# Finer-grained start-up loads in the attention phase, and a full-size output buffer in the finish phase

A Trainium2 kernel in raw Bass, reviewed for correctness before it was run.

## The reference

~~~python
import numpy as np
import jax
import jax.numpy as jnp
def _softmax(x, axis=-1):
    return jax.nn.softmax(x, axis=axis)
def _gelu(x):
    return jax.nn.gelu(x, approximate=True)
def _silu(x):
    return jax.nn.silu(x)
def _sigmoid(x):
    return jax.nn.sigmoid(x)
def _layernorm(x, axis=-1, eps=1e-05):
    m = jnp.mean(x, axis=axis, keepdims=True)
    v = jnp.var(x, axis=axis, keepdims=True)
    return (x - m) / jnp.sqrt(v + eps)
def _scatter_add(tgt, idx, src, axis=0):
    return tgt.at[idx].add(src)
def _segment_sum(src, seg, n):
    return jax.ops.segment_sum(src, seg, n)
kernel_name = 'mk_decoder_postln_d1_seqx_r8_ac1edb'
def setup_inputs(seed: int=0):
    np.random.seed(seed)
    _w = jnp.asarray
    def _rec_inputs():
        import jax
        import jax.numpy as jnp
        _rk = jax.random.key(seed)
        x = 7.22e-05 + 1 * jax.random.normal(jax.random.fold_in(_rk, 1), (32, 128, 128), jnp.float32)
        _lenS = 128 - jax.random.randint(jax.random.fold_in(_rk, 7), (32,), 0, max(1, 128 // 4) + 1, jnp.int32)
        _lenS2 = 128 - jax.random.randint(jax.random.fold_in(_rk, 8), (32,), 0, max(1, 128 // 4) + 1, jnp.int32)
        _ctx_1024P = jax.random.normal(jax.random.fold_in(_rk, 11), (32, 16, 128), jnp.float32)
        _ctx_1024c = jax.random.dirichlet(jax.random.fold_in(_rk, 511), 0.3 * jnp.ones((16,), jnp.float32), (32, 128))
        _ctx_1024t = jnp.einsum('bsk,bkd->bsd', _ctx_1024c, _ctx_1024P)
        _ctx_1024t = _ctx_1024t * jax.lax.rsqrt(jnp.mean(jnp.square(_ctx_1024t)) + 1e-12) * 0.953939
        ctx_1024 = 4.13588e-05 + 0.999923 * (_ctx_1024t + 0.3 * jax.random.normal(jax.random.fold_in(_rk, 611), (32, 128, 128), jnp.float32))
        return (x, ctx_1024)
    x, ctx_1024 = _rec_inputs()
    def _L0_attn_setup():
        import jax, jax.numpy as jnp
        import numpy as np
        H, DK, DV, L = (16, 64, 64, 64)
        B, S, D = (4, 1024, 128)
        key = jax.random.key(seed)
        k = jax.random.split(key, 6)
        w = 0.02
        return {'x': jax.random.normal(k[0], (B, S, D), jnp.float32), 'Wq': jax.random.normal(k[1], (D, H * DK), jnp.float32) * w, 'Wk': jax.random.normal(k[2], (D, H * DK), jnp.float32) * w, 'Wv': jax.random.normal(k[3], (D, H * DV), jnp.float32) * w, 'Wo': jax.random.normal(k[4], (H * DV, D), jnp.float32) * w, 'betas': jax.random.normal(k[5], (1, H, 1, DV), jnp.float32)}
    _L0_attn_all = _L0_attn_setup()
    _L0_attn_in = {k: v for k, v in _L0_attn_all.items() if k in ('Wq', 'Wk', 'Wv', 'Wo', 'betas')}
    del _L0_attn_all
    def _L0_xattn_setup():
        import jax, jax.numpy as jnp
        import numpy as np
        EMBED_DIM = 128
        HEAD_DIM = 128
        GAMMA = 0.96875
        THETA = 10000.0
        SCALE_BASE = 512.0
        def _dup_interleave(x):
            return jnp.repeat(x, 2, axis=-1)
        def _rotate_half(x):
            x_even = x[..., ::2]
            x_odd = x[..., 1::2]
            return jnp.stack((-x_odd, x_even), axis=-1).reshape(x.shape)
        def _xpos(x, offset=0, inverse_scale=False):
            l = x.shape[-2]
            half = HEAD_DIM // 2
            scale_vec = (jnp.arange(0, HEAD_DIM, 2, dtype=jnp.float32) + 0.4 * HEAD_DIM) / (1.4 * HEAD_DIM)
            pos = jnp.arange(offset, offset + l, dtype=jnp.float32)
            scale = scale_vec[None, :] ** (pos / SCALE_BASE)[:, None]
            freqs = 1.0 / THETA ** (jnp.arange(half, dtype=jnp.float32) / half)
            sin_in = pos[:, None] * freqs[None, :]
            sin, cos = (jnp.sin(sin_in), jnp.cos(sin_in))
            if inverse_scale:
                scale = 1.0 / scale
            return x * _dup_interleave(cos * scale) + _rotate_half(x) * _dup_interleave(sin * scale)
        def _decay_mask(l, gamma):
            idx = jnp.arange(l, dtype=jnp.float32)
            diff = idx[:, None] - idx[None, :]
            return jnp.where(diff >= 0, gamma ** diff, 0.0)
        key = jax.random.key(seed)
        k1, k2, k3, k4, k5, k6 = jax.random.split(key, 6)
        B, L = (4, 256)
        s = 1.0 / np.sqrt(EMBED_DIM)
        return {'q': jax.random.normal(k1, (B, L, EMBED_DIM), dtype=jnp.float32), 'k': jax.random.normal(k2, (B, L, EMBED_DIM), dtype=jnp.float32), 'v': jax.random.normal(k3, (B, L, EMBED_DIM), dtype=jnp.float32), 'Wq': jax.random.normal(k4, (EMBED_DIM, HEAD_DIM), dtype=jnp.float32) * s, 'Wk': jax.random.normal(k5, (EMBED_DIM, HEAD_DIM), dtype=jnp.float32) * s, 'Wv': jax.random.normal(k6, (EMBED_DIM, HEAD_DIM), dtype=jnp.float32) * s}
    _L0_xattn_all = _L0_xattn_setup()
    _L0_xattn_in = {k: v for k, v in _L0_xattn_all.items() if k in ('Wq', 'Wk', 'Wv')}
    del _L0_xattn_all
    def _L0_ffn_setup():
        import jax, jax.numpy as jnp
        import numpy as np
        D_MODEL = 128
        D_HIDDEN = 512
        NUM_EXPERTS = 8
        B, T = (2, 256)
        key = jax.random.key(seed)
        ks = jax.random.split(key, 8)
        s = 0.02
        x = jax.random.normal(ks[0], (B, T, D_MODEL), dtype=jnp.float32)
        Wg = jax.random.normal(ks[1], (D_MODEL, NUM_EXPERTS), dtype=jnp.float32) * s
        bg = jnp.zeros((NUM_EXPERTS,), dtype=jnp.float32)
        W1 = jax.random.normal(ks[2], (NUM_EXPERTS, D_MODEL, D_HIDDEN), dtype=jnp.float32) * s
        b1 = jnp.zeros((NUM_EXPERTS, D_HIDDEN), dtype=jnp.float32)
        W2 = jax.random.normal(ks[3], (NUM_EXPERTS, D_HIDDEN, D_MODEL), dtype=jnp.float32) * s
        b2 = jnp.zeros((NUM_EXPERTS, D_MODEL), dtype=jnp.float32)
        return {'x': x, 'Wg': Wg, 'bg': bg, 'W1': W1, 'b1': b1, 'W2': W2, 'b2': b2}
    _L0_ffn_all = _L0_ffn_setup()
    _L0_ffn_in = {k: v for k, v in _L0_ffn_all.items() if k in ('Wg', 'bg', 'W1', 'b1', 'W2', 'b2')}
    del _L0_ffn_all
    return {'x': x, 'ctx_1024': ctx_1024, 'L0_attn_Wq': _L0_attn_in['Wq'], 'L0_attn_Wk': _L0_attn_in['Wk'], 'L0_attn_Wv': _L0_attn_in['Wv'], 'L0_attn_Wo': _L0_attn_in['Wo'], 'L0_attn_betas': _L0_attn_in['betas'], 'L0_xattn_Wq': _L0_xattn_in['Wq'], 'L0_xattn_Wk': _L0_xattn_in['Wk'], 'L0_xattn_Wv': _L0_xattn_in['Wv'], 'L0_ffn_Wg': _L0_ffn_in['Wg'], 'L0_ffn_bg': _L0_ffn_in['bg'], 'L0_ffn_W1': _L0_ffn_in['W1'], 'L0_ffn_b1': _L0_ffn_in['b1'], 'L0_ffn_W2': _L0_ffn_in['W2'], 'L0_ffn_b2': _L0_ffn_in['b2']}
def reference(x, ctx_1024, L0_attn_Wq, L0_attn_Wk, L0_attn_Wv, L0_attn_Wo, L0_attn_betas, L0_xattn_Wq, L0_xattn_Wk, L0_xattn_Wv, L0_ffn_Wg, L0_ffn_bg, L0_ffn_W1, L0_ffn_b1, L0_ffn_W2, L0_ffn_b2):
    import jax
    import jax.numpy as jnp
    def _L0_attn_ref(x, Wq, Wk, Wv, Wo, betas):
        import jax, jax.numpy as jnp
        import numpy as np
        H, DK, DV, L = (16, 64, 64, 64)
        B, S, D = (4, 1024, 128)
        Bx, Sx, Dx = x.shape
        n_seg = Sx // L
        xs = x.reshape(Bx, n_seg, L, Dx)
        def proj(W, dh):
            p = jnp.einsum('bnld,df->bnlf', xs, W)
            return p.reshape(Bx, n_seg, H, L, dh).transpose(1, 0, 2, 3, 4)
        q = proj(Wq, DK)
        k = proj(Wk, DK)
        v = proj(Wv, DV)
        gate = jax.nn.sigmoid(betas)
        scale = 1.0 / jnp.sqrt(jnp.float32(DK))
        def step(carry, qkv):
            mem, zc = carry
            qs, ks, vs = qkv
            sq = jax.nn.elu(qs) + 1.0
            mem = mem + jnp.einsum('bhsk,bhsv->bhkv', sq, vs)
            zc = zc + (jax.nn.elu(ks) + 1.0).sum(axis=-2, keepdims=True)
            scores = jnp.einsum('bhsk,bhtk->bhst', qs, ks) * scale
            att_dot = jnp.einsum('bhst,bhtv->bhsv', jax.nn.softmax(scores, axis=-1), vs)
            num = jnp.einsum('bhsk,bhkv->bhsv', sq, mem)
            den = sq.sum(axis=-1, keepdims=True) * zc
            att = gate * (num / den) + (1.0 - gate) * att_dot
            out_seg = att.reshape(Bx, L, H * DV) @ Wo
            return ((mem, zc), out_seg)
        mem0 = jnp.zeros((Bx, H, DK, DV), x.dtype)
        zc0 = jnp.zeros((Bx, H, 1, DK), x.dtype)
        _, outs = jax.lax.scan(step, (mem0, zc0), (q, k, v))
        return outs.transpose(1, 0, 2, 3).reshape(Bx, Sx, Dx)
    def _L0_xattn_ref(q, k, v, Wq, Wk, Wv):
        import jax, jax.numpy as jnp
        import numpy as np
        EMBED_DIM = 128
        HEAD_DIM = 128
        GAMMA = 0.96875
        THETA = 10000.0
        SCALE_BASE = 512.0
        def _dup_interleave(x):
            return jnp.repeat(x, 2, axis=-1)
        def _rotate_half(x):
            x_even = x[..., ::2]
            x_odd = x[..., 1::2]
            return jnp.stack((-x_odd, x_even), axis=-1).reshape(x.shape)
        def _xpos(x, offset=0, inverse_scale=False):
            l = x.shape[-2]
            half = HEAD_DIM // 2
            scale_vec = (jnp.arange(0, HEAD_DIM, 2, dtype=jnp.float32) + 0.4 * HEAD_DIM) / (1.4 * HEAD_DIM)
            pos = jnp.arange(offset, offset + l, dtype=jnp.float32)
            scale = scale_vec[None, :] ** (pos / SCALE_BASE)[:, None]
            freqs = 1.0 / THETA ** (jnp.arange(half, dtype=jnp.float32) / half)
            sin_in = pos[:, None] * freqs[None, :]
            sin, cos = (jnp.sin(sin_in), jnp.cos(sin_in))
            if inverse_scale:
                scale = 1.0 / scale
            return x * _dup_interleave(cos * scale) + _rotate_half(x) * _dup_interleave(sin * scale)
        def _decay_mask(l, gamma):
            idx = jnp.arange(l, dtype=jnp.float32)
            diff = idx[:, None] - idx[None, :]
            return jnp.where(diff >= 0, gamma ** diff, 0.0)
        qh = _xpos(q @ Wq, offset=0, inverse_scale=False)
        kh = _xpos(k @ Wk, offset=0, inverse_scale=True)
        vh = v @ Wv
        L = qh.shape[-2]
        mask = _decay_mask(L, GAMMA)
        scores = jnp.einsum('bld,bmd->blm', qh, kh) * mask[None, :, :]
        return scores @ vh
    def _L0_ffn_ref(x, Wg, bg, W1, b1, W2, b2):
        import jax, jax.numpy as jnp
        import numpy as np
        D_MODEL = 128
        D_HIDDEN = 512
        NUM_EXPERTS = 8
        B, T = (2, 256)
        gate_logits = jnp.einsum('btd,de->bte', x, Wg) + bg
        gate_scores = jax.nn.softmax(gate_logits, axis=-1)
        top1_idx = jnp.argmax(gate_scores, axis=-1)
        top1_mask = jax.nn.one_hot(top1_idx, NUM_EXPERTS, dtype=x.dtype)
        top1_weight = jnp.sum(gate_scores * top1_mask, axis=-1, keepdims=True)
        h = jax.nn.silu(jnp.einsum('btd,edh->bteh', x, W1) + b1)
        o = jnp.einsum('bteh,ehd->bted', h, W2) + b2
        y = jnp.sum(o * top1_mask[..., None], axis=2) * top1_weight
        return y
    x = _layernorm(x + _L0_attn_ref(x, L0_attn_Wq, L0_attn_Wk, L0_attn_Wv, L0_attn_Wo, L0_attn_betas), axis=-1)
    x = _layernorm(x + _L0_xattn_ref(x, ctx_1024, ctx_1024, L0_xattn_Wq, L0_xattn_Wk, L0_xattn_Wv), axis=-1)
    x = _layernorm(x + _L0_ffn_ref(x, L0_ffn_Wg, L0_ffn_bg, L0_ffn_W1, L0_ffn_b1, L0_ffn_W2, L0_ffn_b2), axis=-1)
    return x
_drawn_inputs = setup_inputs
def setup_inputs(seed=0):
    import zlib
    import numpy as np
    out = dict(_drawn_inputs(seed))
    spreads = {'L0_ffn_bg': (0.0, 0.665), 'L0_ffn_b1': (0.0, 0.8), 'L0_ffn_b2': (0.0, 0.458)}
    factors = {'L0_attn_Wq': 8.0,
     'L0_attn_Wk': 8.0,
     'L0_attn_Wv': 2.817,
     'L0_attn_Wo': 2.798,
     'L0_attn_betas': 8.0,
     'L0_ffn_Wg': 3.047,
     'L0_ffn_W1': 6.127,
     'L0_ffn_W2': 5.623}
    for name, (base, spread) in spreads.items():
        noise = np.random.default_rng([zlib.crc32(name.encode()), seed]).standard_normal(out[name].shape)
        drawn = base * np.exp(spread * noise) if base else spread * noise
        out[name] = jnp.asarray(drawn.astype(out[name].dtype))
    for name, factor in factors.items():
        out[name] = (out[name] * factor).astype(out[name].dtype)
    return out
~~~

## The kernel before

This version passed the check below.

Parts that the change does not touch are left out, as marked.

~~~python
from contextlib import ExitStack
import numpy as np
import concourse.bass as bass
from concourse import mybir
F32 = mybir.dt.float32
U32 = mybir.dt.uint32
ALU = mybir.AluOpType
ACT = mybir.ActivationFunctionType
X = mybir.AxisListType.X
P = 128
B = 32
D = 128
H = 16
SEG = 2
L = 64
DK = 64
C = 16
J = L // H
HF = C * DK
BANK = 512
EPS = 1e-5
SM_SCALE = 1.0 / np.sqrt(DK)
E = 8
HID = 512
FT = HID // P
G = 4
NG = B // G
NT = B + E - 1
def shape_constants():
    ident = np.eye(P, dtype=np.float32)
    tok = np.arange(P)
    head, seg = (tok % L) // J, tok // L
# ... lines 33 to 48 left out
    def row(values):
        return np.tile(np.asarray(values, np.float32).reshape(1, -1), (P, 1))
# ... lines 51 to 57 left out
    spare_row = P * B + tok[:, None] + P * np.arange(NT)[None, :]
    cols = [ident, both, first] + tabs + [decay, iota, below, ones, upto, tile_at, full, token_row, spare_row]
    return np.ascontiguousarray(np.concatenate(cols, axis=1).astype(np.float32))
CONST_AT = {}
_at = 0
for _n, _w in (("ident", P), ("both", P), ("first", P), ("qcos", P), ("qsin", P), ("kcos", P), ("ksin", P),
               ("decay", P), ("iota", E), ("below", P), ("ones", P), ("upto", E * E),
               ("tile_at", NT), ("full", B), ("token_row", B), ("spare_row", NT)):
    CONST_AT[_n] = (_at, _at + _w)
    _at += _w
NCONST = _at
# ... lines 69 to 83 left out
def norm_dve(dve, stats, n, ready, sq_ready):
    mean, var, rstd, tmp = (n[k][:, :] for k in ("mean", "var", "rstd", "tmp"))
    def col(c):
        return stats[:, :, c:c + 1].rearrange("p b o -> p (b o)")
    dve.tensor_tensor(mean, col(1), col(4), ALU.add)
    dve.tensor_tensor(tmp, col(1), col(4), ALU.subtract)
    dve.tensor_tensor(var, col(2), col(5), ALU.add).then_inc(ready, 1)
    dve.wait_ge(ready, 1)
    dve.tensor_scalar(mean, mean, 0.5, None, ALU.mult)
    dve.tensor_scalar(var, var, 1.0 / D, EPS, ALU.mult, ALU.add)
    dve.scalar_tensor_tensor(rstd, tmp, 0.25, tmp, ALU.mult, ALU.mult).then_inc(ready, 1)
    dve.wait_ge(ready, 2)
    dve.tensor_tensor(var, var, rstd, ALU.add).then_inc(ready, 1)
    dve.wait_ge(sq_ready, 1)
    dve.reciprocal(rstd, n["dev"][:, :]).then_inc(ready, 1)
    dve.wait_ge(ready, 4)
    dve.tensor_tensor(tmp, rstd, rstd, ALU.mult).then_inc(ready, 1)
    dve.wait_ge(ready, 5)
    dve.tensor_tensor(tmp, tmp, var, ALU.mult).then_inc(ready, 1)
    dve.wait_ge(ready, 6)
    dve.tensor_scalar(tmp, tmp, -0.5, 1.5, ALU.mult, ALU.add).then_inc(ready, 1)
    dve.wait_ge(ready, 7)
    dve.tensor_tensor(rstd, rstd, tmp, ALU.mult).then_inc(ready, 1)
    dve.wait_ge(ready, 8)
def attention_phase(nc, consts, const, r_all, stats, x, Wq, Wk, Wv, Wo, betas, scratch_qv, scratch_z):
    with ExitStack() as ctx:
        def sb(name, shape):
            return ctx.enter_context(nc.sbuf_tensor(name, shape, F32))
        def sem(name):
            return ctx.enter_context(nc.semaphore(name))
        def cst(name):
            return const[:, CONST_AT[name][0]:CONST_AT[name][1]]
        w_k, w_q, w_v = sb("w_k", [P, HF]), sb("w_q", [P, HF]), sb("w_v", [P, HF])
        w_o = sb("w_o", [P, C // 2, D])
        xT = sb("xT", [P, B + 1, P])
        x_cur = [sb(f"x_cur{i}", [P, P]) for i in range(2)]
# ... lines 120 to 129 left out
        kT = sb("kT", [DK, P, C])
        s_max = sb("s_max", [P, H])
        s_exp = sb("s_exp", [P, H, L])
        row_sum = sb("row_sum", [P, H])
        row_rec = sb("row_rec", [P, H])
        sq_sum = sb("sq_sum", [P, H])
        sq_rec = sb("sq_rec", [P, H])
        ps = sb("ps", [P, H, 2 * DK])
        psT = sb("psT", [P, H, P])
        pos_qv = [sb(f"pos_qv{i}", [P, H, 2 * DK]) for i in range(2)]
        lhs = sb("lhs", [P, SEG, H, DK])
        attT = sb("attT", [P, C // 2, P])
        banks = [ctx.enter_context(nc.psum_tensor(f"bank{i}", [P, BANK], F32)) for i in range(8)]
        proj_bank, turn_bank, score_bank, mix_bank = banks[0:2], banks[2:4], banks[4:6], banks[6:8]
        qk_bank = turn_bank + score_bank
        loaded = sem("loaded")
        beta_loaded = sem("beta_loaded")
        xt_ready, xt_evac = sem("xt_ready"), sem("xt_evac")
        tanh_ready, gate_ready = sem("tanh_ready"), sem("gate_ready")
        x_pad, x_staged = sem("x_pad"), sem("x_staged")
        k_proj, q_proj, v_proj = sem("k_proj"), sem("q_proj"), sem("v_proj")
        k_evac, q_evac, v_evac = sem("k_evac"), sem("q_evac"), sem("v_evac")
        exp_cut, sk_ready, sq_ready, k_summed = sem("exp_cut"), sem("sk_ready"), sem("sq_ready"), sem("k_summed")
        zc_ready, z_rec, z_ready = sem("zc_ready"), sem("z_rec"), sem("z_ready")
        stored_qv, stored_z, z_loaded = sem("stored_qv"), sem("stored_z"), sem("z_loaded")
        qv_loaded = [sem(f"qv_loaded{i}") for i in range(2)]
        v_ready = sem("v_ready")
        turned, qT_evac = sem("turned"), sem("qT_evac")
        kT_early, kT_late = sem("kT_early"), sem("kT_late")
        scored, maxed, shifted, exped = sem("scored"), sem("maxed"), sem("shifted"), sem("exped")
        row_summed, row_inv, p_ready = sem("row_summed"), sem("row_inv"), sem("p_ready")
        sq_summed, sq_inv, sqn_ready = sem("sq_summed"), sem("sq_inv"), sem("sqn_ready")
        ps_turned, psT_evac = sem("ps_turned"), sem("psT_evac")
        mem_ready, mem_evac = sem("mem_ready"), sem("mem_evac")
        att_ready, att_evac = sem("att_ready"), sem("att_evac")
        out_ready, res_ready = sem("out_ready"), sem("res_ready")
        NLOAD = 6
        block = ctx.enter_context(nc.Block())
        @block.sync
        def _(sp):
            sp.dma_start(r_all[:, :, :], x.rearrange("b p d -> p b d")).then_inc(loaded, 16)
            sp.dma_start(const[:, :], consts).then_inc(loaded, 16)
            sp.dma_start(w_k[:, :], Wk).then_inc(loaded, 16)
            sp.dma_start(w_q[:, :], Wq).then_inc(loaded, 16)
            sp.dma_start(w_v[:, :], Wv).then_inc(loaded, 16)
            sp.dma_start(w_o[:, :, :], Wo.rearrange("(c p) m -> p c m", p=P)).then_inc(loaded, 16)
            def step(half, p, one, two):
                if not one:
                    return
                t = 2 * half + p
                sp.wait_ge(v_evac, t + 1)
                sp.wait_ge(sq_ready, t + 1)
                sp.dma_start(scratch_qv[bass.ds(t, 1)].rearrange("o p c e -> (o p) c e"), qv_out[:, :, :]).then_inc(stored_qv, 16)
                sp.wait_ge(stored_qv, 16 * (t + 1))
                for n in range(SEG):
                    src = scratch_qv[bass.ds(t, 1), n * L:(n + 1) * L]
                    sp.dma_start(pos_qv[p][n * L:(n + 1) * L, :, :],
                                 src.rearrange("o (h j) c e -> (o j c) h e", j=J)).then_inc(qv_loaded[p], 16)
                sp.wait_ge(z_ready, t + 1)
                sp.dma_start(scratch_z[bass.ds(t, 1)].rearrange("o h n v -> (o h) n v"), zg[0:L:J, :, :]).then_inc(stored_z, 16)
                if two:
# ... lines 191 to 195 left out
        def _(pool):
# ... lines 197 to 206 left out
            stage_x(0, 0)
            pool.wait_ge(gate_ready, 2)
            def step(half, p, one, two):
                t = 2 * half + p
                if one:
                    stage_x(t + 1, 1 - p)
                if two:
# ... lines 214 to 223 left out
                    for n in range(SEG):
                        s = slice(n * L, (n + 1) * L)
                        pool.tensor_tensor(lhs[0:L, n, :, :], pos_qv[q][s, :, DK:], ungate[s, :, :], ALU.mult).then_inc(v_ready, 1)
                        pool.wait_ge(v_ready, 2 * u + n + 1)
                if one:
                    for hh in range(2):
                        pool.wait_ge(row_inv, 2 * t + hh + 1)
                        if hh == 0 and not is_step(t, 0):
                            pool.wait_ge(ps_turned, 4 * t)
                        s = slice(8 * hh, 8 * hh + 8)
                        pool.tensor_tensor(ps[:, s, 0:DK], s_exp[:, s, :],
                                           row_rec[:, s].unsqueeze(2).to_broadcast([P, 8, L]), ALU.mult).then_inc(p_ready, 1)
            run_steps(pool, step, B)
        @block.tensor
        def _(pe):
            pe.wait_ge(loaded, 16 * NLOAD)
            for g in range(B // 4):
                for i in range(4):
                    last = pe.transpose(banks[g][:, i * P:(i + 1) * P], r_all[:, 4 * g + i, :], cst("ident"))
                last.then_inc(xt_ready, 1)
            def attend(w, f):
                n, hh = f // 2, f % 2
                if f == 0:
                    pe.wait_ge(v_ready, 2 * w + 2)
                    pe.wait_ge(psT_evac, 4 * w + 4)
                    pe.wait_ge(mem_evac, 4 * w + 4)
                if f >= 2:
                    pe.wait_ge(att_evac, 4 * w + f - 1)
                for i in range(8):
                    h = 8 * hh + i
                    last = pe.matmul(mix_bank[f % 2][0:DK, i * L:(i + 1) * L], lhs[:, n, h, :],
                                     psT[:, h, n * L:(n + 1) * L], start=True, stop=True)
                last.then_inc(att_ready, 1)
            def output(w):
                pe.wait_ge(att_evac, 4 * w + 4)
                for c in range(C // 2):
                    last = pe.matmul(proj_bank[1][:, 0:D], attT[:, c, :], w_o[:, c, :], start=(c == 0), stop=(c == C // 2 - 1))
                last.then_inc(out_ready, 1)
            def step(half, p, one, two):
# ... lines 263 to 270 left out
                def turn_qk(f):
# ... lines 272 to 275 left out
                    for i in range(4):
                        last = pe.transpose(qk_bank[f][:, i * P:(i + 1) * P], qk_tok[:, 4 * f + i, :], cst("ident"))
                    last.then_inc(turned, 1)
                def turn_ps(f):
# ... lines 280 to 290 left out
                    for i in range(4):
                        last = pe.transpose(turn_bank[f % 2][:, i * P:(i + 1) * P], ps[:, 4 * f + i, :], cst("ident"))
                    last.then_inc(ps_turned, 1)
                def remember(f):
# ... lines 295 to 313 left out
                        pe.wait_ge(kT_late, 2 * t + 2)
                    for i in range(8):
                        if i == 0:
                            tok = J * 8 * hh
                            pe.matmul(score_bank[hh][:, 0:L], qT[:, tok:tok + 2 * J, :], kT[:, tok:tok + J, :],
                                      start=True, stop=True)
                        for n in range(1 if i == 0 else 0, SEG):
                            tok = n * L + J * (8 * hh + i)
                            last = pe.matmul(score_bank[hh][n * L:(n + 1) * L, i * L:(i + 1) * L],
                                             qT[:, tok:tok + J, :], kT[:, tok:tok + J, :], start=True, stop=True)
                    last.then_inc(scored, 1)
                if one:
                    pe.wait_ge(x_staged, t + 1)
                    if not is_step(t, 0):
                        pe.wait_ge(z_rec, t)
                    project(proj_bank, w_k, 0, k_proj)
                    if not is_step(t, 0):
                        pe.wait_ge(v_evac, t)
                    project(proj_bank, w_k, 1, k_proj)
                if three:
                    attend(t - 2, 0)
                for hh in range(2):
                    if one:
                        if is_step(t, 1):
                            pe.wait_ge(qT_evac, hh + 1)
                            pe.wait_ge(kT_early, hh + 1)
                        elif not is_step(t, 0):
                            pe.wait_ge(psT_evac, 4 * t - 5 + hh)
                        project(turn_bank, w_q, hh, q_proj)
                    if three:
                        attend(t - 2, 1 + hh)
                for hh in range(2):
                    if one:
                        pe.wait_ge(k_evac, 2 * t + hh + 1)
                        project(proj_bank, w_v, hh, v_proj)
                    if three and hh == 0:
                        attend(t - 2, 3)
                if one:
                    for f in range(4):
                        turn_qk(f)
                if three:
                    if one:
                        pe.wait_ge(v_evac, t + 1)
                    else:
                        pe.wait_ge(res_ready, t - 2)
                    output(t - 2)
                if one:
                    pe.wait_ge(k_summed, t + 1)
                    pe.wait_ge(v_evac, t + 1)
                    pe.matmul(proj_bank[0][:, 0:DK], cst("both"), k_sum[:, :], start=True, stop=True)
                    pe.matmul(proj_bank[0][:, DK:2 * DK], cst("first"), k_sum[:, :], start=True, stop=True).then_inc(zc_ready, 1)
                if two:
                    turn_ps(0)
                    turn_ps(1)
                    remember(0)
                    remember(1)
                    turn_ps(2)
                    turn_ps(3)
                if one:
                    score(0)
                if two:
                    remember(2)
                    remember(3)
# ... lines 377 to 384 left out
        def _(act):
# ... lines 386 to 399 left out
            def step(half, p, one, two):
# ... lines 401 to 403 left out
                def evac_qk(slot, hh):
                    proj, evac = ((q_proj, q_evac), (k_proj, k_evac))[slot]
                    bank = (turn_bank, proj_bank)[slot][hh][:, :].rearrange("p (c k) -> p c k", c=8)
                    s = slice(slot * DK, (slot + 1) * DK)
                    c = slice(8 * hh, 8 * hh + 8)
                    act.wait_ge(proj, 2 * t + hh + 1)
                    if hh == 0 and slot == 1 and not is_step(t, 0):
# ... lines 411 to 455 left out
                if one:
                    for hh in range(2):
                        act.wait_ge(shifted, 2 * t + hh + 1)
                        s = slice(8 * hh, 8 * hh + 8)
                        act.activation(s_exp[:, s, :], s_exp[:, s, :], ACT.Exp, scale=float(SM_SCALE)).then_inc(exped, 1)
            run_steps(act, step, B)
            act.wait_ge(out_ready, B - 1)
            for f in range(4):
                evac_att(B - 1, f)
        @block.vector
        def _(dve):
            dve.wait_ge(tanh_ready, 2)
            dve.tensor_scalar(ungate[:, :, :], ungate[:, :, :], -0.5, 0.5, ALU.mult, ALU.add).then_inc(gate_ready, 1)
            dve.tensor_scalar(gate[:, :], gate[:, :], 0.5, 0.5, ALU.mult, ALU.add).then_inc(gate_ready, 1)
            dve.wait_ge(gate_ready, 2)
            def residual(b):
                dve.wait_ge(out_ready, b + 1)
                rb = r_all[:, bass.ds(b, 1), :].rearrange("p o d -> p (o d)")
                dve.tensor_tensor(rb, proj_bank[1][:, 0:D], rb, ALU.add).then_inc(res_ready, 1)
                dve.wait_ge(res_ready, b + 1)
                dve.wait_ge(loaded, 16 * NLOAD)
                dve.bn_stats(stats[:, bass.ds(b, 1), :].rearrange("p o d -> p (o d)"), rb)
            def step(half, p, one, two):
                t = 2 * half + p
                u = t - 1
                q = 1 - p
                hq = half if p == 1 else half - 1
                def evac_k(f):
                    dve.wait_ge(turned, 4 * t + f + 1)
                    if f == 0 and not is_step(t, 0):
                        dve.wait_ge(scored, 2 * t)
                    dve.tensor_copy(kT[:, :, 4 * f:4 * f + 4],
                                    qk_bank[f][DK:, :].rearrange("p (c s) -> p s c", c=4)).then_inc(kT_early, 1)
                def evac_memory(f):
                    dve.wait_ge(mem_ready, 4 * u + f + 1)
                    if f == 0:
# ... lines 492 to 494 left out
                    for n in range(SEG):
                        s = slice(4 * f, 4 * f + 4)
                        bank = mix_bank[f % 2][DK:, :].rearrange("p (h n k) -> p h n k", n=SEG, h=4)
                        last = dve.tensor_tensor(lhs[DK:, 1 - n, s, :], bank[:, :, n, :], zg_all[L:, s, n, :], ALU.mult)
# ... lines 499 to 545 left out
                if one:
                    for hh in range(2):
                        s = slice(8 * hh, 8 * hh + 8)
                        bank = score_bank[hh][:, :].rearrange("p (h t) -> p h t", h=8)
                        dve.wait_ge(scored, 2 * t + hh + 1)
# ... lines 551 to 556 left out
                    for hh in range(2):
                        s = slice(8 * hh, 8 * hh + 8)
                        dve.wait_ge(exped, 2 * t + hh + 1)
                        dve.tensor_reduce(row_sum[:, s], s_exp[:, s, :], X, ALU.add).then_inc(row_summed, 1)
# ... lines 561 to 564 left out
def retention_phase(nc, const, r_all, stats, ctx_in, Wq, Wk, Wv, preload, sorted_x):
    with ExitStack() as ctx:
        def sb(name, shape):
            return ctx.enter_context(nc.sbuf_tensor(name, shape, F32))
        def sem(name):
            return ctx.enter_context(nc.semaphore(name))
        def cst(name):
            return const[:, CONST_AT[name][0]:CONST_AT[name][1]]
        def four(ap):
            return ap.unsqueeze(1).to_broadcast([P, G, P])
        wq, wk, wv = sb("r_wq", [P, D]), sb("r_wk", [P, D]), sb("r_wv", [P, D])
        wq_rot, wk_rot = sb("wq_rot", [P, D]), sb("wk_rot", [P, D])
        norm = {n: sb("r_" + n, [P, B]) for n in ("mean", "var", "dev", "rstd", "tmp")}
        x1 = [sb(f"x1_{i}", [P, G, D]) for i in range(2)]
        cx = [sb(f"cx_{i}", [P, G, D]) for i in range(2)]
# ... lines 580 to 587 left out
        bank = {n: ctx.enter_context(nc.psum_tensor(f"r_{n}", [P, BANK], F32)) for n in names}
# ... lines 589 to 601 left out
        def _(sp):
            sp.dma_start(wq[:, :], Wq).then_inc(w_loaded, 16)
            sp.dma_start(wk[:, :], Wk).then_inc(w_loaded, 16)
            sp.dma_start(wv[:, :], Wv).then_inc(w_loaded, 16)
            def step(half, p, one, two):
                t = 2 * half + p
                if one:
                    if not is_step(t, 0, 1):
                        sp.wait_ge(cx_turned, t - 1)
                    sp.dma_start(cx[p][:, :, :], ctx_in[bass.ds(G * t, G)].rearrange("b p d -> p b d")).then_inc(cx_loaded[p], 16)
            run_steps(sp, step, NG)
            for target, source in preload:
                sp.dma_start(target, source).then_inc(preloaded, 16)
# ... lines 615 to 618 left out
        def _(pool):
# ... lines 620 to 622 left out
            def step(half, p, one, two):
                t = 2 * half + p
                if one:
                    pool.wait_ge(x1_ready, t + 1)
                    pool.tensor_copy(r_all[:, bass.ds(G * t, G), :], x1[p][:, :, :]).then_inc(x1_kept, 1)
                    pool.wait_ge(scaled, 4 * t + 2)
                    if not is_step(t, 0, 1):
# ... lines 630 to 632 left out
                    pool.tensor_tensor(kh[p][:, :, :], k_cos[:, :, :], k_sin[:, :, :], ALU.add).then_inc(kh_ready, 1)
            run_steps(pool, step, NG)
        @block.tensor
        def _(pe):
            def step(half, p, one, two):
# ... lines 638 to 641 left out
                if one:
# ... lines 643 to 645 left out
                    for i in range(G):
                        last = pe.transpose(bank["cxt"][:, i * P:(i + 1) * P], cx[p][:, i, :], cst("ident"))
                    last.then_inc(cx_turned, 1)
                    pe.wait_ge(x1_ready, t + 1)
                    if not is_step(t, 0):
                        pe.wait_ge(v_evac, t)
                    for i in range(G):
                        last = pe.transpose(bank["x1t"][:, i * P:(i + 1) * P], x1[p][:, i, :], cst("ident"))
                    last.then_inc(x1_turned, 1)
                if two:
# ... lines 656 to 677 left out
                if two:
# ... lines 679 to 684 left out
                    last.then_inc(out_done, 1)
            run_steps(pe, step, NG)
        @block.scalar
        def _(act):
            norm_act(act, norm, dev_in, dev_out)
            def step(half, p, one, two):
                t = 2 * half + p
                if one:
# ... lines 693 to 701 left out
                    act.activation(vh[p][:, :, :], bank["x1t"][:, :].rearrange("p (g t) -> p g t", g=G), ACT.Copy).then_inc(v_evac, 1)
            run_steps(act, step, NG)
        @block.vector
        def _(dve):
            norm_dve(dve, stats, norm, dev_in, dev_out)
            dve.wait_ge(w_loaded, 48)
            for w, rot in ((wq, wq_rot), (wk, wk_rot)):
# ... lines 709 to 752 left out
def gate_phase(nc, const, r_all, x2_row, stats, top, tile_expert, biases, Wg, bg, b1, sorted_x):
    with ExitStack() as ctx:
        def sb(name, shape):
            return ctx.enter_context(nc.sbuf_tensor(name, shape, F32))
        def sem(name):
            return ctx.enter_context(nc.semaphore(name))
# ... lines 759 to 772 left out
        place = ctx.enter_context(nc.sbuf_tensor("place", [P, B], U32))
        b1_bank = ctx.enter_context(nc.psum_tensor("b1_bank", [P, BANK], F32))
        rank_bank = ctx.enter_context(nc.psum_tensor("rank_bank", [P, 2, B, E], F32))
        turn = [ctx.enter_context(nc.psum_tensor(f"g_turn{i}", [P, BANK], F32)) for i in range(2)]
        logit_bank = [ctx.enter_context(nc.psum_tensor(f"g_logit{i}", [P, BANK], F32)) for i in range(2)]
# ... lines 778 to 790 left out
        def _(pe):
            pe.wait_ge(w_loaded, 48)
            pe.transpose(b1_bank[:, 0:E * FT], b1_rows[:, :], cst("ident")[0:E * FT, 0:E * FT]).then_inc(b1_turned, 1)
            def step(half, p, one, two):
                t = 2 * half + p
# ... lines 796 to 830 left out
        def _(pool):
# ... lines 832 to 837 left out
            pool.tensor_copy(x2_row[:, :, D:].rearrange("p b o -> p (b o)"), cst("token_row")).then_inc(x2_kept, 1)
            pool.wait_ge(x2_kept, NG + 1)
            pool.wait_ge(placed, 1)
            for b in range(B):
# ... lines 842 to 845 left out
        def _(dve):
# ... lines 847 to 854 left out
            def step(half, p, one, two):
                t = 2 * half + p
                if one:
# ... lines 858 to 860 left out
                    for i in range(G):
                        b = G * t + i
                        last = dve.tensor_scalar(x2[p][:, i, :], r_all[:, bass.ds(b, 1), :].rearrange("p o d -> p (o d)"),
                                                 norm["mean"][:, bass.ds(b, 1)], norm["rstd"][:, bass.ds(b, 1)], ALU.subtract, ALU.mult)
                    last.then_inc(x2_ready, 1)
                if not is_step(t, 0, 1):
                    add_bias(t - 2, p)
            run_steps(dve, step, NG)
            add_bias(NG - 1, (NG - 1) % 2)
            def bc(t):
                return t[:, :].unsqueeze(2).to_broadcast([P, B, E])
            iota = cst("iota").unsqueeze(1).to_broadcast([P, B, E])
            dve.wait_ge(logit_ready, NG)
            dve.tensor_reduce(top[:, :], logits[:, :, :], X, ALU.max).then_inc(done, 1)
            dve.wait_ge(done, 1)
# ... lines 876 to 934 left out
def expert_phase(nc, const, w1, w2, biases, tile_expert, sorted_x, y_rows):
    with ExitStack() as ctx:
        def sb(name, shape):
            return ctx.enter_context(nc.sbuf_tensor(name, shape, F32))
        def sem(name):
            return ctx.enter_context(nc.semaphore(name))
        def two(name, shape):
            return [sb(f"{name}{i}", shape) for i in range(2)]
        def banks(name):
            return [ctx.enter_context(nc.psum_tensor(f"{name}{i}", [P, BANK], F32)) for i in range(2)]
        ident = const[:, CONST_AT["ident"][0]:CONST_AT["ident"][1]]
        xs = sb("xs", [P, NT + 1, D + 1])
        x_cur, xT, w1_cur, b_cur = two("e_x", [P, D]), two("e_xT", [P, P]), two("w1_cur", [P, HID]), two("b_cur", [P, FT + D])
        hT, y = two("hT", [P, FT, P]), two("y", [P, D])
        row = [ctx.enter_context(nc.sbuf_tensor(f"row{i}", [P, 1], U32)) for i in range(2)]
        turn_bank, y_bank = banks("e_turn"), banks("y_bank")
        h_bank = [banks("h_bank_a"), banks("h_bank_b")]
        cuts = (0, 3, 12, 24, NT)
        x_loaded = [sem(f"xs_loaded{i}") for i in range(len(cuts) - 1)]
        pad_done, x_staged, turned, xT_evac = sem("pad_done"), sem("e_x_staged"), sem("e_turned"), sem("e_xT_evac")
        b_staged = sem("b_staged")
        w1_staged, hid, hid_done = sem("w1_staged"), sem("hid"), sem("hid_done")
        y_done, y_added, row_ready = sem("y_done"), sem("y_added"), sem("row_ready")
        stored = [sem(f"y_stored{i}") for i in range(2)]
        block = ctx.enter_context(nc.Block())
        def expert_of(eng, t):
            return eng.value_load(tile_expert[0:1, bass.ds(t, 1)], min_val=0, max_val=E - 1)
        @block.sync
        def _(sp):
            rows = sorted_x.rearrange("(t p) d -> p t d", p=P)
            for i, ready in enumerate(x_loaded):
                a, z = cuts[i], cuts[i + 1]
                sp.dma_start(xs[:, a:z, :], rows[:, a:z, :]).then_inc(ready, 16)
        @block.gpsimd
        def _(pool):
# ... lines 970 to 976 left out
            stage_b(1, 1)
            for ready in x_loaded:
                pool.wait_ge(ready, 16)
            def step(half, p, one, two):
                t = 2 * half + p
                if two:
                    u, q = t - 1, 1 - p
                    if not is_step(t, 1, 2):
                        pool.wait_ge(stored[q], 16 * (half if p == 1 else half - 1))
                    pool.tensor_copy(row[q][:, :], xs[:, bass.ds(u, 1), D:].rearrange("p o d -> p (o d)")).then_inc(row_ready, 1)
                    pool.wait_ge(row_ready, u + 1)
# ... lines 988 to 991 left out
                    pool.indirect_dma_start(y_rows, bass.IndirectOffsetOnAxis(ap=row[q][:, :], axis=0),
                                            y[q][:, :], None).then_inc(stored[q], 16)
            run_steps(pool, step, NT, peeled=2)
            pool.wait_ge(stored[0], 16 * ((NT + 1) // 2))
            pool.wait_ge(stored[1], 16 * (NT // 2))
        @block.tensor
        def _(pe):
            def turn(t, p):
                pe.wait_ge(x_staged, t + 1)
                if not is_step(t, 0, 1):
                    pe.wait_ge(xT_evac, t - 1)
                pe.transpose(turn_bank[p][:, 0:P], x_cur[p][:, :], ident).then_inc(turned, 1)
            turn(0, 0)
            def step(half, p, one, two):
# ... lines 1006 to 1030 left out
        def _(act):
            def stage_x(t, p):
# ... lines 1033 to 1035 left out
                act.activation(x_cur[p][:, :], xs[:, bass.ds(t, 1), 0:D].rearrange("p o d -> p (o d)"), ACT.Copy).then_inc(x_staged, 1)
            act.wait_ge(x_loaded[0], 16)
            stage_x(0, 0)
            stage_x(1, 1)
            act.wait_ge(pad_done, 1)
            for ready in x_loaded[1:]:
                act.wait_ge(ready, 16)
            def step(half, p, one, two):
# ... lines 1044 to 1059 left out
        def _(dve):
# ... lines 1061 to 1070 left out
            def step(half, p, one, two):
# ... lines 1072 to 1079 left out
                if two:
                    dve.wait_ge(y_done, u + 1)
                    if not is_step(t, 1, 2):
                        dve.wait_ge(stored[q], 16 * (half if p == 1 else half - 1))
                    dve.tensor_tensor(y[q][:, :], y_bank[q][:, 0:D], b_cur[q][:, FT:],
                                      ALU.add).then_inc(y_added, 1)
            run_steps(dve, step, NT, peeled=2)
def finish_phase(nc, r_all, x2_row, stats, top, y_rows, out):
    with ExitStack() as ctx:
        def sb(name, shape):
            return ctx.enter_context(nc.sbuf_tensor(name, shape, F32))
        def sem(name):
            return ctx.enter_context(nc.semaphore(name))
        y_tok = sb("y_tok", [P, B, D])
        norm = {n: sb("o_" + n, [P, B]) for n in ("mean", "var", "dev", "rstd", "tmp")}
        o = [sb(f"o_{i}", [P, G, D]) for i in range(2)]
        y_loaded = [sem(f"y_loaded{g}") for g in range(NG)]
        added, stats_done, dev_in, dev_out, o_ready = sem("f_added"), sem("f_stats"), sem("f_dev_in"), sem("f_dev_out"), sem("o_ready")
        stored = [sem(f"o_stored{i}") for i in range(2)]
        block = ctx.enter_context(nc.Block())
        @block.sync
        def _(sp):
            for g in range(NG):
                b = G * g
                sp.dma_start(y_tok[:, b:b + G, :], y_rows[b * P:(b + G) * P, :].rearrange("(b p) d -> p b d", p=P)).then_inc(y_loaded[g], 16)
            for g in range(NG):
                sp.wait_ge(o_ready, g + 1)
                sp.dma_start(out[G * g:G * g + G].rearrange("b p d -> p b d"), o[g % 2][:, :, :]).then_inc(stored[g % 2], 16)
            for i in range(2):
                sp.wait_ge(stored[i], 16 * NG // 2)
        @block.scalar
        def _(act):
            norm_act(act, norm, dev_in, dev_out)
        @block.vector
        def _(dve):
            for g in range(NG):
                dve.wait_ge(y_loaded[g], 16)
                for b in range(G * g, G * g + G):
                    last = dve.scalar_tensor_tensor(r_all[:, b, :], y_tok[:, b, :], top[:, b:b + 1], x2_row[:, b, 0:D], ALU.mult, ALU.add)
                last.then_inc(added, 1)
                dve.wait_ge(added, g + 1)
                for b in range(G * g, G * g + G):
                    last = dve.bn_stats(stats[:, b, :], r_all[:, b, :])
                last.then_inc(stats_done, 1)
            dve.wait_ge(stats_done, NG)
            norm_dve(dve, stats, norm, dev_in, dev_out)
            for g in range(NG):
                if g >= 2:
                    dve.wait_ge(stored[g % 2], 16 * (g // 2))
                for i in range(G):
                    b = G * g + i
                    last = dve.tensor_scalar(o[g % 2][:, i, :], r_all[:, b, :], norm["mean"][:, b:b + 1], norm["rstd"][:, b:b + 1],
                                             ALU.subtract, ALU.mult)
                last.then_inc(o_ready, 1)
def build(nc, x, context, Wq, Wk, Wv, Wo, betas, xWq, xWk, xWv, Wg, bg, W1, b1, W2, b2, consts, out):
    with ExitStack() as ctx:
        const = ctx.enter_context(nc.sbuf_tensor("const", [P, NCONST], F32))
        r_all = ctx.enter_context(nc.sbuf_tensor("r_all", [P, B, D], F32))
        stats = ctx.enter_context(nc.sbuf_tensor("stats", [P, B, 6], F32))
        scratch_qv = nc.dram_tensor("scratch_qv", (B, P, C, 2 * DK), F32, kind="Internal").ap()
        scratch_z = nc.dram_tensor("scratch_z", (B, H, 2, DK), F32, kind="Internal").ap()
        sorted_x = nc.dram_tensor("sorted_x", (NT * P, D + 1), F32, kind="Internal").ap()
        y_rows = nc.dram_tensor("y_rows", ((B + NT) * P, D), F32, kind="Internal").ap()
        attention_phase(nc, consts, const, r_all, stats, x, Wq, Wk, Wv, Wo, betas, scratch_qv, scratch_z)
        w1 = ctx.enter_context(nc.sbuf_tensor("w1", [P, E, HID], F32))
        w2 = ctx.enter_context(nc.sbuf_tensor("w2", [P, E, FT, D], F32))
        biases = ctx.enter_context(nc.sbuf_tensor("biases", [P, E, FT + D], F32))
        top = ctx.enter_context(nc.sbuf_tensor("top", [P, B], F32))
        tile_expert = ctx.enter_context(nc.sbuf_tensor("tile_expert", [P, NT], U32))
        preload = ((w1[:, :, :], W1.rearrange("e d h -> d e h")),
                   (w2[:, :, :, :], W2.rearrange("e (f p) d -> p e f d", p=P)),
                   (biases[:, :, FT:], b2.rearrange("(o e) d -> o e d", o=1).to_broadcast([P, E, D])))
        retention_phase(nc, const, r_all, stats, context, xWq, xWk, xWv, preload, sorted_x)
        x2_row = ctx.enter_context(nc.sbuf_tensor("x2_row", [P, B, D + 1], F32))
        gate_phase(nc, const, r_all, x2_row, stats, top, tile_expert, biases, Wg, bg, b1, sorted_x)
        expert_phase(nc, const, w1, w2, biases, tile_expert, sorted_x, y_rows)
        finish_phase(nc, r_all, x2_row, stats, top, y_rows, out)
_NAMES = ["x", "ctx_1024", "L0_attn_Wq", "L0_attn_Wk", "L0_attn_Wv", "L0_attn_Wo", "L0_attn_betas",
          "L0_xattn_Wq", "L0_xattn_Wk", "L0_xattn_Wv", "L0_ffn_Wg", "L0_ffn_bg", "L0_ffn_W1", "L0_ffn_b1",
          "L0_ffn_W2", "L0_ffn_b2"]
def kernel(**inputs):
# ... lines 1161 to 1166 left out
    for name in _NAMES:
        a = _np.ascontiguousarray(inputs[name])
        arrays[f"in_{name}_dram"] = a
        args.append(nc.dram_tensor(f"in_{name}_dram", a.shape, _mybir.dt.from_np(a.dtype), kind="ExternalInput").ap())
    a = shape_constants()
    arrays["in_consts_dram"] = a
    args.append(nc.dram_tensor("in_consts_dram", a.shape, _mybir.dt.from_np(a.dtype), kind="ExternalInput").ap())
    args.append(nc.dram_tensor("out_0_dram", (B, P, D), F32, kind="ExternalOutput").ap())
# ... lines 1175 to 1178 left out
~~~

## The change

The start of the attention phase waited for six DMAs under one semaphore before the first transpose could run. The change loads the identity first, splits x into four pieces, and gives each weight and the remaining constants a semaphore of their own, so TensorE waits for each operand but `w_o` only where it first needs it. In the finish phase the two rotating output tiles become one buffer for all 32 sequences, so VectorE no longer waits for output stores, and a single semaphore counts those stores.

~~~diff
--- before.py
+++ after.py
@@ -141,9 +141,12 @@
         attT = sb("attT", [P, C // 2, P])
         banks = [ctx.enter_context(nc.psum_tensor(f"bank{i}", [P, BANK], F32)) for i in range(8)]
         proj_bank, turn_bank, score_bank, mix_bank = banks[0:2], banks[2:4], banks[4:6], banks[6:8]
         qk_bank = turn_bank + score_bank
-        loaded = sem("loaded")
+        XL = 4
+        x_loaded = [sem(f"x_loaded{i}") for i in range(XL)]
+        ident_loaded, const_loaded = sem("ident_loaded"), sem("const_loaded")
+        wk_loaded, wq_loaded, wv_loaded, wo_loaded = (sem(n) for n in ("wk_loaded", "wq_loaded", "wv_loaded", "wo_loaded"))
         beta_loaded = sem("beta_loaded")
         xt_ready, xt_evac = sem("xt_ready"), sem("xt_evac")
         tanh_ready, gate_ready = sem("tanh_ready"), sem("gate_ready")
         x_pad, x_staged = sem("x_pad"), sem("x_staged")
@@ -162,18 +165,22 @@
         ps_turned, psT_evac = sem("ps_turned"), sem("psT_evac")
         mem_ready, mem_evac = sem("mem_ready"), sem("mem_evac")
         att_ready, att_evac = sem("att_ready"), sem("att_evac")
         out_ready, res_ready = sem("out_ready"), sem("res_ready")
-        NLOAD = 6
         block = ctx.enter_context(nc.Block())
         @block.sync
         def _(sp):
-            sp.dma_start(r_all[:, :, :], x.rearrange("b p d -> p b d")).then_inc(loaded, 16)
-            sp.dma_start(const[:, :], consts).then_inc(loaded, 16)
-            sp.dma_start(w_k[:, :], Wk).then_inc(loaded, 16)
-            sp.dma_start(w_q[:, :], Wq).then_inc(loaded, 16)
-            sp.dma_start(w_v[:, :], Wv).then_inc(loaded, 16)
-            sp.dma_start(w_o[:, :, :], Wo.rearrange("(c p) m -> p c m", p=P)).then_inc(loaded, 16)
+            ident = slice(*CONST_AT["ident"])
+            rest = slice(CONST_AT["ident"][1], NCONST)
+            sp.dma_start(const[:, ident], consts[:, ident]).then_inc(ident_loaded, 16)
+            for i in range(XL):
+                b = slice(i * B // XL, (i + 1) * B // XL)
+                sp.dma_start(r_all[:, b, :], x[b].rearrange("b p d -> p b d")).then_inc(x_loaded[i], 16)
+            sp.dma_start(w_k[:, :], Wk).then_inc(wk_loaded, 16)
+            sp.dma_start(w_q[:, :], Wq).then_inc(wq_loaded, 16)
+            sp.dma_start(w_v[:, :], Wv).then_inc(wv_loaded, 16)
+            sp.dma_start(const[:, rest], consts[:, rest]).then_inc(const_loaded, 16)
+            sp.dma_start(w_o[:, :, :], Wo.rearrange("(c p) m -> p c m", p=P)).then_inc(wo_loaded, 16)
             def step(half, p, one, two):
                 if not one:
                     return
                 t = 2 * half + p
@@ -235,10 +242,12 @@
                                            row_rec[:, s].unsqueeze(2).to_broadcast([P, 8, L]), ALU.mult).then_inc(p_ready, 1)
             run_steps(pool, step, B)
         @block.tensor
         def _(pe):
-            pe.wait_ge(loaded, 16 * NLOAD)
+            pe.wait_ge(ident_loaded, 16)
             for g in range(B // 4):
+                if 4 * g % (B // XL) == 0:
+                    pe.wait_ge(x_loaded[4 * g // (B // XL)], 16)
                 for i in range(4):
                     last = pe.transpose(banks[g][:, i * P:(i + 1) * P], r_all[:, 4 * g + i, :], cst("ident"))
                 last.then_inc(xt_ready, 1)
             def attend(w, f):
@@ -325,15 +334,19 @@
                 if one:
                     pe.wait_ge(x_staged, t + 1)
                     if not is_step(t, 0):
                         pe.wait_ge(z_rec, t)
+                    if is_step(t, 0):
+                        pe.wait_ge(wk_loaded, 16)
                     project(proj_bank, w_k, 0, k_proj)
                     if not is_step(t, 0):
                         pe.wait_ge(v_evac, t)
                     project(proj_bank, w_k, 1, k_proj)
                 if three:
                     attend(t - 2, 0)
                 for hh in range(2):
+                    if is_step(t, 0):
+                        pe.wait_ge(wq_loaded, 16)
                     if one:
                         if is_step(t, 1):
                             pe.wait_ge(qT_evac, hh + 1)
                             pe.wait_ge(kT_early, hh + 1)
@@ -342,8 +355,10 @@
                         project(turn_bank, w_q, hh, q_proj)
                     if three:
                         attend(t - 2, 1 + hh)
                 for hh in range(2):
+                    if is_step(t, 0):
+                        pe.wait_ge(wv_loaded, 16)
                     if one:
                         pe.wait_ge(k_evac, 2 * t + hh + 1)
                         project(proj_bank, w_v, hh, v_proj)
                     if three and hh == 0:
@@ -357,8 +372,11 @@
                     else:
                         pe.wait_ge(res_ready, t - 2)
                     output(t - 2)
                 if one:
+                    if is_step(t, 0):
+                        pe.wait_ge(const_loaded, 16)
+                        pe.wait_ge(wo_loaded, 16)
                     pe.wait_ge(k_summed, t + 1)
                     pe.wait_ge(v_evac, t + 1)
                     pe.matmul(proj_bank[0][:, 0:DK], cst("both"), k_sum[:, :], start=True, stop=True)
                     pe.matmul(proj_bank[0][:, DK:2 * DK], cst("first"), k_sum[:, :], start=True, stop=True).then_inc(zc_ready, 1)
@@ -472,9 +490,9 @@
                 dve.wait_ge(out_ready, b + 1)
                 rb = r_all[:, bass.ds(b, 1), :].rearrange("p o d -> p (o d)")
                 dve.tensor_tensor(rb, proj_bank[1][:, 0:D], rb, ALU.add).then_inc(res_ready, 1)
                 dve.wait_ge(res_ready, b + 1)
-                dve.wait_ge(loaded, 16 * NLOAD)
+                dve.wait_ge(gate_ready, 2)
                 dve.bn_stats(stats[:, bass.ds(b, 1), :].rearrange("p o d -> p (o d)"), rb)
             def step(half, p, one, two):
                 t = 2 * half + p
                 u = t - 1
@@ -1091,23 +1109,22 @@
         def sem(name):
             return ctx.enter_context(nc.semaphore(name))
         y_tok = sb("y_tok", [P, B, D])
         norm = {n: sb("o_" + n, [P, B]) for n in ("mean", "var", "dev", "rstd", "tmp")}
-        o = [sb(f"o_{i}", [P, G, D]) for i in range(2)]
+        o = sb("o", [P, B, D])
         y_loaded = [sem(f"y_loaded{g}") for g in range(NG)]
         added, stats_done, dev_in, dev_out, o_ready = sem("f_added"), sem("f_stats"), sem("f_dev_in"), sem("f_dev_out"), sem("o_ready")
-        stored = [sem(f"o_stored{i}") for i in range(2)]
+        stored = sem("o_stored")
         block = ctx.enter_context(nc.Block())
         @block.sync
         def _(sp):
             for g in range(NG):
                 b = G * g
                 sp.dma_start(y_tok[:, b:b + G, :], y_rows[b * P:(b + G) * P, :].rearrange("(b p) d -> p b d", p=P)).then_inc(y_loaded[g], 16)
             for g in range(NG):
                 sp.wait_ge(o_ready, g + 1)
-                sp.dma_start(out[G * g:G * g + G].rearrange("b p d -> p b d"), o[g % 2][:, :, :]).then_inc(stored[g % 2], 16)
-            for i in range(2):
-                sp.wait_ge(stored[i], 16 * NG // 2)
+                sp.dma_start(out[G * g:G * g + G].rearrange("b p d -> p b d"), o[:, G * g:G * g + G, :]).then_inc(stored, 16)
+            sp.wait_ge(stored, 16 * NG)
         @block.scalar
         def _(act):
             norm_act(act, norm, dev_in, dev_out)
         @block.vector
@@ -1123,13 +1140,10 @@
                 last.then_inc(stats_done, 1)
             dve.wait_ge(stats_done, NG)
             norm_dve(dve, stats, norm, dev_in, dev_out)
             for g in range(NG):
-                if g >= 2:
-                    dve.wait_ge(stored[g % 2], 16 * (g // 2))
-                for i in range(G):
-                    b = G * g + i
-                    last = dve.tensor_scalar(o[g % 2][:, i, :], r_all[:, b, :], norm["mean"][:, b:b + 1], norm["rstd"][:, b:b + 1],
+                for b in range(G * g, G * g + G):
+                    last = dve.tensor_scalar(o[:, b, :], r_all[:, b, :], norm["mean"][:, b:b + 1], norm["rstd"][:, b:b + 1],
                                              ALU.subtract, ALU.mult)
                 last.then_inc(o_ready, 1)
 def build(nc, x, context, Wq, Wk, Wv, Wo, betas, xWq, xWk, xWv, Wg, bg, W1, b1, W2, b2, consts, out):
     with ExitStack() as ctx:
~~~

## The check

The check is the build for the chip, then a run in the instruction-level simulator with its race detector on. The run must end, and the outputs must be finite and agree with the reference within bounds. The ways it can end:

A. it passes
B. a data race: two accesses to the same memory (SBUF, PSUM or DRAM) that nothing orders, a PSUM bank conflict among them
C. a semaphore race: a wait that different increments can meet, or an increment or clear that is not ordered with a wait and can change what the wait sees
D. deadlock or hang: instructions wait on each other for ever, whether the build finds the cycle, the simulator stops, or the run times out
E. NaN or inf turns up in an output or on the way
F. wrong values: finite, but they differ from the reference by more than the check allows
G. a read of memory that was never written or still holds another tile's data, or an access out of bounds
H. the build refuses the kernel: no space, an operand or instruction that the hardware rules do not allow, or a check of the builder such as low-precision accumulation
I. the chip stops the program with an error

## The review, before the run

**Constants.** `CONST_AT["ident"]` is (0, 128) and `rest` is (128, NCONST), so the two DMAs are disjoint and cover the whole tensor. In the attention code shown, TensorE alone reads constants. Its `ident` reads follow `pe.wait_ge(ident_loaded, 16)`. At step 0, `turn_qk` may run while `rest` is still landing, but it reads only the first 128 columns. `both` and `first` are read after `pe.wait_ge(const_loaded, 16)` at step 0, and later steps follow in TensorE's order. The expert phase already reads one range of `xs` while other ranges load, so the detector accepts disjoint ranges of one tensor.

**x into `r_all`.** `B // XL` is 8, so each DMA fills 8 sequences. The TensorE loop has g = 0..7, and `4 * g % 8 == 0` holds for g = 0, 2, 4, 6, which wait on `x_loaded[0..3]`. Group g reads sequences 4g..4g+3, always inside a piece already awaited. All four pieces are awaited before step 0.

VectorE's residual reads and writes `r_all` after `out_ready`, which TensorE raises later, so the x loads are ordered before it. The old code's `tensor_tensor` on `rb` also ran before `dve.wait_ge(loaded, ...)` and relied on the same chain.

**Weights.** `wk_loaded` is awaited before the first `project(proj_bank, w_k, 0, k_proj)`. `wq_loaded` and `wv_loaded` come before their projections. `wo_loaded` is awaited in step 0, while the first `output` runs at t = 2. All these waits sit in the step where `is_step(t, 0)` holds, and `one` is true there. SP issues the loads without any wait ahead of them, so no cycle can form.

**Semaphores.** Each new load semaphore has one DMA and a wait for exactly 16. Repeating `wq_loaded` and `wv_loaded` for both `hh` is harmless. The attention phase goes from 49 semaphores to 58, against the 256 on the core, of which some are reserved. The wait before `bn_stats` becomes `gate_ready >= 2`. VectorE raises that semaphore exactly twice and has already waited for it, so it holds on every trip. The `bn_stats` read itself is ordered by `res_ready`.

**Finish phase.** `o` is [128, 32, 128] fp32. Group g writes sequences 4g..4g+3 once, and the store reads that same slice after `sp.wait_ge(o_ready, g + 1)`. No slot is reused, so dropping the wait on `stored` is sound. Eight stores add 8 × 16 = 128, and the only wait is for 16 × NG = 128, the full total. No partial count can be met by the wrong DMA.

**Space.** At the finish phase the kernel holds roughly, per partition:
- constants 6 KiB, `r_all` 16 KiB, `stats` under 1 KiB
- `w1` and `w2` 32 KiB, `biases` 4 KiB, `x2_row` 16 KiB
- `y_tok` 16 KiB and `o` 16 KiB

That is about 107 KiB of some 208 KiB usable.

**Memory reuse across phases.** The larger `o` can now overlay expert buffers that the old pair may not have reached, among them `w1_cur`, `b_cur`, `hT`, `y`. With xs = 40 × 129 × 4 = 20640 bytes, the old finish buffers took about 21120 bytes and the new ones about 33408. The expert `Block` ends first, and Pool there waits for both `stored` semaphores. Earlier phases overlay each other's buffers in the same way, and that version passed.

**Shapes and numerics.** `x[b].rearrange("b p d -> p b d")` is [128, 8, 128], matching `r_all[:, b, :]`. The store shapes match too. No arithmetic or dtype changes.

**Least trusted place.** The elided ScalarE, VectorE and Pool code of the attention phase is the weakest point. An access there to a constant or weight, ordered only through TensorE's former wait for all loads, would now race. A leftover use of `loaded` would fail the build. Visible code gives TensorE alone these operands, and the remaining tables serve later phases, behind the block end. Both old uses of `loaded` in view are replaced.

Chances: A 0.91, B 0.03, C 0.015, D 0.01, E 0.003, F 0.007, G 0.01, H 0.012, I 0.003.

Forecast: A.

## The result

The version passed the check.

## Which parts matter

Each of these was run through the same check:

- the change without its part at lines 1107 to 1131 (from `sp.dma_start(out[G * g:G * g + G].rearrange("b p d -> p b d"), o[g % 2`) of the kernel before: was refused by the build ("IndexError: too many indices for AP: access pattern is 2-dimensional, but 3 were indexed /   line 1193, in kernel: build(nc, *args) /   line 1174, in build: finish_phase(nc, r_all, x2_row, stats, top, y_rows, out)")

## Why

The build and the race-checked run decide that this version holds. The following is how the printed code accounts for it.

**One semaphore, one load.** Before, six DMAs shared `loaded`, and the waits asked for `16 * NLOAD` = 96, the full total. After, TensorE wants operands one at a time. Each of the ten loads (identity, four pieces of x, three weights, remaining constants, `w_o`) has its own semaphore and is awaited at 16.

SP issues them in a convenient order, but they need not complete in that order. The Trainium skill, "DMA: Bandwidth & Descriptors", says completion is not first-in first-out per issuing engine. It also says a wait on a semaphore shared by two DMAs in flight can pass before the first has landed. Keeping `loaded` with waits at 16, 32 and so on would therefore have broken the ordering (not run).

**x into `r_all`.** `B // XL` is 8. TensorE's test `4 * g % (B // XL) == 0` holds at g = 0, 2, 4 and 6, and selects pieces 0 to 3. Group g = 2 reads sequences 8 to 11, the start of piece 1, just after that piece's wait. Testing `g % 4 == 0` instead would have let g = 2 read piece 1 unawaited (not run). VectorE's later read and write of `r_all` follow `dve.wait_ge(out_ready, b + 1)`, which TensorE raises after all four waits.

**Weights and constants.** The `wk_loaded`, `wq_loaded` and `wv_loaded` waits each stand before the first `project` that uses the weight. `cst("ident")` and `rest` are disjoint column ranges, so the step 0 transposes in `turn_qk` may run while `rest` lands. `const_loaded` is awaited before `cst("both")` and `cst("first")`. `wo_loaded` is awaited in step 0, and the first real `output(t - 2)` has t = 2. Leaving out the `const_loaded` and `wo_loaded` waits would have let the `both` matmul read columns with nothing ordering it after their load (not run).

**The replaced VectorE wait.** `dve.wait_ge(gate_ready, 2)` stands before `bn_stats`. VectorE raises `gate_ready` twice and already waited for 2 before any step, so it cannot block. What orders the read is `dve.wait_ge(res_ready, b + 1)`.

**Finish phase.** The old pair of tiles needed `dve.wait_ge(stored[g % 2], 16 * (g // 2))`, because group 2 reused the tile of group 0. With `o = sb("o", [P, B, D])` every group has its own four sequences, so nothing is reused. `sp.wait_ge(o_ready, g + 1)` orders each store after its writes. All eight stores may share `stored`, since the only wait is for 16 × 8 = 128, the full total. Dropping the VectorE wait while keeping two tiles would have let it write a tile still being stored (not run).

**The part left out.** With the part from the output store line onward left as before, the build refused with "too many indices for AP: access pattern is 2-dimensional, but 3 were indexed". Indexing the new three-dimensional `o` as `o[g % 2]` removes one dimension, and three more indices do not fit. This shows that the buffer's shape and its uses must change together. It does not test the ordering.

**Not settled.** No run removed any one load wait, so the need for each rests on reading. The definitions of `is_step`, `run_steps` and `three` are left out above. No timing is shown, so any gain is unmeasured.

## On a chip

The load waits and the final store wait ask for a full count, which the Trainium skill, "DMA: Bandwidth & Descriptors", gives as the point where the data has landed, so this ordering should not depend on the simulator's DMA timing. No chip run is shown, so correctness there and any start-up saving remain open.

## The review in hindsight

The forecast was right. The deciding step was matching each new semaphore to one DMA and one place of first use: "Each new load semaphore has one DMA and a wait for exactly 16", together with the waits at g = 0, 2, 4, 6 for the pieces of x. For the finish phase it counted 8 × 16 = 128 against the one wait, and saw that no slot of `o` is used twice.

It also caught the less obvious point that `gate_ready` adds no ordering and that `res_ready` carries the `bn_stats` read.

The thinnest step is the overlay of expert buffers by the larger `o`. It named the end of the expert `Block` and Pool's waits for both `stored` semaphores, and for the rest leaned on "Earlier phases overlay each other's buffers in the same way, and that version passed", which is an analogy rather than an ordering traced line by line. The pass supports it. The review also did not say that the finish-phase edits depend on one another, which the run with one part left out showed.

## What to carry to other kernels

When one load barrier is split into several and the DMAs are in flight together, give each DMA its own semaphore, or wait only for the full total of a shared one: issue order on one engine does not order completions. For each operand, find the first read on every engine and check that its wait comes before it, directly or through a semaphore raised later. When rotating tiles become one full-size buffer, change the allocation and every use together; before dropping the reuse wait, check that no slot is written twice and that nothing else relied on that wait.
